# A change to a kernel

A Trainium2 kernel in raw Bass. Each change is traced through the code before it is run; then its result is given, and at the end why.

## The inputs

From the reference program:

~~~python
kernel_name = 'mk_gnn_resnorm_d4_gnn_r32_3a6d0f'
~~~

The reference program's inputs, by name, type and shape:

~~~text
x: float32 [10000, 512]
src: int32 [5000]
dst: int32 [5000]
edge_type_2: int32 [5000]
edge_weight: float32 [5000]
L0_gnn_W1: float32 [512, 256]
L0_gnn_b1: float32 [256]
L0_gnn_W2: float32 [256, 512]
L0_gnn_b2: float32 [512]
L1_gnn_basis1: float32 [30, 512, 512]
L1_gnn_att1: float32 [2, 30]
L1_gnn_gate_w1: float32 [2, 512, 1]
L1_gnn_root1: float32 [512, 512]
L1_gnn_bias1: float32 [512]
L1_gnn_basis2: float32 [30, 512, 512]
L1_gnn_att2: float32 [2, 30]
L1_gnn_gate_w2: float32 [2, 512, 1]
L1_gnn_root2: float32 [512, 512]
L1_gnn_bias2: float32 [512]
L2_gnn_W_qkv: float32 [1536, 512]
L2_gnn_b_qkv: float32 [1536]
L2_gnn_W_ff: float32 [512, 512]
L2_gnn_b_ff: float32 [512]
L3_gnn_W_l: float32 [512, 512]
L3_gnn_W_r: float32 [512, 512]
L3_gnn_b: float32 [512]
~~~

## The kernel

This version passes the check below. Parts that the changes do not touch are left out, as marked.

~~~python
import concourse.bass as bass
from concourse import mybir
from contextlib import ExitStack
F32, F32R, BF16, I32 = mybir.dt.float32, mybir.dt.float32r, mybir.dt.bfloat16, mybir.dt.int32
ALU, ACT, AX = mybir.AluOpType, mybir.ActivationFunctionType, mybir.AxisListType
N, EDGES, DM, DH = 10000, 5000, 512, 256
HEADS, DK = 8, 64
RELATIONS, BASES = 2, 30
NODE_COLS = -(-N // 128)
NODE_SPAN = NODE_COLS * 128
NODE_STEPS = NODE_COLS
ET, EP = 40, 125
D_TILES = -(-EDGES // 128)
# ... lines 14 to 16 left out
def prepare(nc, persist, src, dst, edge_type, edge_weight):
    P = persist
# ... lines 19 to 22 left out
    with ctx:
        def sb(name, shape, dt=F32):
            return ctx.enter_context(nc.sbuf_tensor(name, shape, dt))
        def sem(name):
            return ctx.enter_context(nc.semaphore(name))
        raw_i = sb("raw_i", [ET, 3, EP], I32)
        raw_f = sb("raw_f", [ET, 4, EP])
        edge = sb("edge", [EP, 4, ET])
# ... lines 31 to 56 left out
        table = {d: sb(f"table_{d}", [128, tag[d].cols]) for d in "DS"}
# ... lines 58 to 101 left out
        def _(dve):
# ... lines 103 to 164 left out
            link(nc.vector.tensor_copy(start["D"][:, :], ps_tot["D"][:, 0:NODE_COLS]))
# ... lines 166 to 177 left out
            def advance(d, t, first):
                cols = tag[d].cols
                if first:
                    nc.vector.tensor_copy(table[d][:, :], start[d][:, :]).then_inc(table_step[d], 1)
# ... lines 182 to 185 left out
            def halve(d, t, first):
# ... lines 187 to 189 left out
                nc.vector.tensor_copy(table_hi[d][:, :], table[d][:, :]).then_inc(table_step[d], 1)
# ... lines 191 to 214 left out
            dve.wait_ge(lookup_read["D"], ET)
            dve.wait_ge(lookup_read["S"], ET)
            for d in "DS":
# ... lines 218 to 230 left out
                link(nc.vector.tensor_scalar(value[:, 0, :], edge[:, 0 if d == "D" else 1, :], 1.0, None, ALU.add))
                link(nc.vector.tensor_scalar(value[:, 1, :], edge[:, 3 if d == "D" else 0, :], 1.0, None, ALU.add))
# ... lines 233 to 241 left out
                dve.wait_ge(pe_steps, 6 if d == "D" else 7)
# ... lines 243 to 270 left out
            link(nc.vector.tensor_scalar(mask[:, 0:NODE_COLS], total["D"][:, :], 1.0, None, ALU.max))
# ... lines 272 to 276 left out
            link(nc.vector.tensor_copy(idsT["D"][0:40, :], ps_tot["S"][0:40, 128:256]))
            mark["transposed"] = link(nc.vector.tensor_copy(idsT["S"][:, :], ps_tot["S"][0:41, 256:384]))
            dve.wait_ge(reloaded, 80)
            for n, out in enumerate((P.last_D, P.last_S0, P.last_S1, P.dinv, P.rdeg)):
# ... lines 281 to 301 left out
        def _(pe):
# ... lines 303 to 317 left out
            for d in "DS":
# ... lines 319 to 322 left out
                if d == "D":
# ... lines 324 to 346 left out
            for d in "DS":
                pe.wait_ge(dve_steps, mark["ordering operands " + d])
                if d == "S":
                    pe.wait_ge(dve_steps, mark["sorted D"])
# ... lines 351 to 361 left out
            def weigh(t, begin, end):
                for m in range(3):
                    last = nc.tensor.matmul(ps_edge[:, 0:NODE_COLS], oh_lo["D"][:, bass.ds(t, 1), :].rearrange("p a c -> p (a c)"),
# ... lines 365 to 372 left out
            for n in range(5):
                out = ps_tot["D"][0:NODE_COLS, n * 128:(n + 1) * 128] if n < 4 else ps_tot["S"][0:NODE_COLS, 0:128]
                nc.tensor.transpose(out, node_f[:, n, :], P.ident[:, :])
            nc.tensor.transpose(ps_tot["S"][0:40, 128:256], sorted_f["D"][:, 0, 0:40], P.ident[:, :])
            nc.tensor.transpose(ps_tot["S"][0:41, 256:384], sorted_f["S"][:, 0, 0:41], P.ident[:, :]).then_inc(pe_steps, 1)
        @block.sync
        def _(sp):
# ... lines 380 to 382 left out
            for a, out in ((dst, key_bc["D"]), (src, key_bc["S"]), (edge_type, low_bc)):
# ... lines 384 to 392 left out
            for n in range(5):
                sp.dma_start(col0[:, n:n + 1], pos_dram[n][N - 128:N].rearrange("(p a) -> p a", a=1)).then_inc(reloaded, 16)
# ... lines 395 to 397 left out
def combine_bases(nc, mixed_w, all_att, all_basis):
    QUARTERS = 4
# ... lines 400 to 405 left out
    with ctx:
# ... lines 407 to 431 left out
        def _(act):
            for l in range(2):
                for q in range(QUADS):
                    for c in range(4):
# ... lines 436 to 439 left out
                        nc.scalar.activation(mixed[:, (l * QUADS + q) % 2, 2 * c, :], ps[:, 2 * c % 4, :], ACT.Copy)\
# ... lines 441 to 450 left out
        def _(pe):
            pe.wait_ge(att_loaded, 2 * QUARTERS * RELATIONS * 16)
            for l in range(2):
                for q in range(QUADS):
                    for c in range(4):
                        g = 4 * (l * QUADS + q) + c
                        pe.wait_ge(bases_loaded[c], 16 * (l * QUADS + q + 1))
                        for h in range(GROUPS):
                            if g >= 2:
                                pe.wait_ge(copied_act if h == 0 else copied_dve, g - 1)
                            for j in range(4):
                                col = (4 * h + j) * 512
                                last = nc.tensor.matmul(ps[32 * j:32 * j + 32, (2 * c + h) % 4, :], att[l][:, :],
                                                        bases[:, c, col:col + 512], start=True, stop=True)
                            last.then_inc(mixed_done, 1)
        @block.sync
        def _(sp):
            sp.wait_ge(att_zeroed, 2)
            with nc.allow_non_contiguous_dma(reason="60 coefficients"):
                for l in range(2):
                    for s in range(QUARTERS):
                        for r in range(RELATIONS):
                            col = QUARTERS * r + s
                            sp.dma_start(att[l][s:K:QUARTERS, col:col + 1],
# ... lines 475 to 485 left out
class Ordering:
    def __init__(self, tiles, cols, gather, same_run):
        self.tiles, self.cols, self.gather, self.same_run = tiles, cols, gather, same_run
class Step:
# ... lines 490 to 499 left out
    def back(self, k):
        return Step(self.c - k, self.i)
def pipelined(eng, n, *stages):
    lag = max(l for l, _ in stages)
    head = lag + 4 + (n - lag) % 4
    for j in range(head):
        for l, stage in stages:
            if j >= l:
                stage(Step(j - l))
    with eng.Fori(0, (n - head) // 4) as i:
        for s in range(4):
            for l, stage in stages:
                stage(Step(head + s - l, i))
    for j in range(n, n + lag):
        for l, stage in stages:
            if j - l < n:
                stage(Step(j - l))
PASSES = {"N1": NODE_STEPS, "E1": D_TILES, "N2": NODE_STEPS, "E2": D_TILES, "N3": NODE_STEPS,
          "E3": S_TILES, "N4": NODE_STEPS, "E4": S_TILES, "N5": NODE_STEPS, "E5": D_TILES,
          "E6": D_TILES, "N6": NODE_STEPS, "E7": D_TILES, "N7": NODE_STEPS}
DENSE = ("N1", "N3", "E3", "N4", "E4", "N5", "E5", "E6", "E7", "N7")
TRANSPOSED = ("N1", "E1", "E2", "N3", "E3", "N4", "E4", "N5", "E5", "E6", "E7", "N7")
SCANNED = ("E1", "E2", "E3", "E4", "E6", "E7")
# ... lines 523 to 528 stand in the diff
    def __init__(self, sem, passes, credit=0):
        self.sem, self.credit, self.first, self.last, at = sem, credit, {}, {}, 0
        for p, n in PASSES.items():
            self.first[p] = at
            at += n if p in passes else 0
            self.last[p] = at
    def done(self, p, step):
        return self.sem, step.number(self.credit + self.first[p] + 1)
    def free(self, p, step, depth):
        return self.sem, step.number(self.credit + self.first[p] + 1 - depth)
    def through(self, p):
        return self.sem, self.credit + self.last[p]
class Ring:
    def __init__(self, sems, passes, credit=0):
        self.sems, self.credit, self.first, at = sems, credit, {}, 0
        for p, n in PASSES.items():
# ... lines 545 to 547 left out
    def slot(self, p, step):
        return (self.first[p] + step.c) % 4
    def sem(self, p, step):
        return self.sems[self.slot(p, step)]
    def done(self, p, step):
        return self.sem(p, step), step.quarter(self.first[p])
    def free(self, p, step):
        return self.sem(p, step), step.quarter(self.first[p])
    def through(self, p):
        n = self.first[p] + (PASSES[p] if p in self.passes else 0)
        return [(self.sems[s], self.credit + 16 * len(range(s, n, 4))) for s in range(4)]
def layers_block(nc, P, x, out, par, drams):
    X = drams
    ctx = ExitStack()
    with ctx:
        def sb(name, shape, dt=F32):
            return ctx.enter_context(nc.sbuf_tensor(name, shape, dt))
        def sem(name):
            return ctx.enter_context(nc.semaphore(name))
        rows = sb("rows", [128, 5, 4, DM])
        xin, agg, agg2, res, outs = (rows[:, n, :, :] for n in range(5))
# ... lines 569 to 575 left out
        b1 = sb("b1", [128, DH])
        b2, bias1, bias2, bff, b3 = (sb(n, [128, DM]) for n in ("b2", "bias1", "bias2", "bff", "b3"))
        bqkv = sb("bqkv", [128, 3, DM])
        gate = sb("gate", [128, RELATIONS, DM])
        prod = sb("prod", [128, DM])
        srow = sb("srow", [HEADS, D_TILES * 128])
        scores = sb("scores", [128, 2, HEADS])
        att = sb("att", [HEADS, 2, 128])
        list_col = [sb(f"list_col{n}", [128, 4], I32) for n in range(2)]
        z = sb("z", [128, 4])
        g = sb("g", [128, 4])
        sq = sb("sq", [128, 4])
        rn = sb("rn", [128, 4])
# ... lines 589 to 594 stand in the diff
        pT = ctx.enter_context(nc.psum_tensor("pT", [128, 2, DM], F32))
        pM = ctx.enter_context(nc.psum_tensor("pM", [128, 6, DM], F32))
        loaded = Ring([sem(f"loaded{s}") for s in range(4)], LOADED)
        gathered = Ring([sem(f"gathered{s}") for s in range(4)], GATHERED)
        agg_in = Ring([sem(f"agg_in{s}") for s in range(4)], GATHERS + ("E5",))
# ... lines 600 to 609 stand in the diff
        scanned = Tally(sem("scanned"), SCANNED)
        scaled = Tally(sem("scaled"), ("E1", "E2", "E3", "E4", "E6"))
        gated = Tally(sem("gated"), ("E3", "E4"))
        sigmoid = Tally(sem("sigmoid"), ("E3", "E4"))
        summed = Tally(sem("summed"), ("N2", "N3", "N6"))
        product = Tally(sem("product"), TRANSPOSED, credit=2)
        evacuated = Tally(sem("evacuated"), [p for p in TRANSPOSED if p != "E5"], credit=2)
        added = Tally(sem("added"), ("N2", "N4", "N5"))
        squared = Tally(sem("squared"), ("N3",))
        bounded = Tally(sem("bounded"), ("N3",))
        inv_norm = Tally(sem("inv_norm"), ("N3",))
        silued = Tally(sem("silued"), ("N7",))
        biased = Tally(sem("biased"), ("N7",))
        y_ready = Tally(sem("y_ready"), ("N3", "N5", "N7"))
        bn_done = Tally(sem("bn_done"), NORMED)
        mean_ready = Tally(sem("mean_ready"), NORMED)
        var_ready = Tally(sem("var_ready"), NORMED)
        rstd_ready = Tally(sem("rstd_ready"), NORMED)
        shift_ready = Tally(sem("shift_ready"), NORMED)
        finished = Tally(sem("finished"), ("N2", "N3", "N4", "N5", "N6", "N7"), credit=4)
        scored = Tally(sem("scored"), ("E5",))
        score_T = Tally(sem("score_T"), ("E5",))
        score_kept = Tally(sem("score_kept"), ("E5",))
        qk_added = Tally(sem("qk_added"), ("E5",))
        v_done = Tally(sem("v_done"), ("E5",))
        v_added = Tally(sem("v_added"), ("E5",))
        multiplied = Tally(sem("multiplied"), ("E5",))
        att_cut = Tally(sem("att_cut"), ("E6",))
        att_T = Tally(sem("att_T"), ("E6",))
# ... lines 639 to 645 stand in the diff
        def wait_all(eng, pairs):
            for pair in pairs:
                wait(eng, pair)
        def xin_in(p):
            return loaded if p in LOADED else gathered
        def settle(eng):
            eng.sem_inc(settled, 1)
        def col(table, step):
            return table[:, bass.ds(step.t, 1)]
        def node_rows(array, step):
            return array[N - 128:N, :] if step.i is None and step.c == 0 else \
# ... lines 657 to 665 left out
        WEIGHTS = [("N1", "n", square(par.W1), DM // 128, DH, None),
                   ("E1", "n", square(par.W2), DH // 128, DM, "N1"),
                   ("E3", 0, relation(0, 0), 4, DM, None), ("E3", 1, relation(0, 1), 4, DM, None),
                   ("E3", "n", square(par.root1), 4, DM, "N3"),
                   ("N4", 0, relation(1, 0), 4, DM, "E3"), ("N4", 1, relation(1, 1), 4, DM, "E3"),
                   ("E4", "n", square(par.root2), 4, DM, "N4"),
                   ("N5", 0, square(par.W_qkv[:, 0:DM]), 4, DM, "E4"),
                   ("N5", 1, square(par.W_qkv[:, DM:2 * DM]), 4, DM, "E4"),
                   ("N5", 2, square(par.W_qkv[:, 2 * DM:]), 4, DM, None),
                   ("E5", "n", square(par.W_ff), 4, DM, "N5"),
                   ("N6", 0, square(par.W_l), 4, DM, "E5"), ("N6", 1, square(par.W_r), 4, DM, "E5")]
# ... lines 677 to 680 left out
        def load_weights(sp, p):
            for n, (_, _, source, k, width, _) in weights_before(p):
                if n:
                    sp.wait_ge(w_low, n)
                sp.dma_start(staged[:, 0:k * width].rearrange("p (k n) -> p k n", k=k), source).then_inc(w_loaded, 16)
        def split_weights_high(act, p):
            for n, (_, place, _, k, width, after) in weights_before(p):
                act.wait_ge(w_loaded, 16 * (n + 1))
                if after:
                    wait(act, product.through(after))
                src = staged[:, 0:k * width].rearrange("p (k n) -> p k n", k=k)
                nc.scalar.activation(halves(place)[0][:, 0:k, 0:width], src, ACT.Copy).then_inc(w_high, 1)
        def split_weights_low(dve, p):
            for n, (_, place, _, k, width, after) in weights_before(p):
                dve.wait_ge(w_high, n + 1)
                src = staged[:, 0:k * width].rearrange("p (k n) -> p k n", k=k)
                hi, lo = halves(place)
                nc.vector.tensor_tensor(lo[:, 0:k, 0:width], src, hi[:, 0:k, 0:width].bitcast(F32), ALU.subtract)\
                    .then_inc(w_low, 1)
        XIN_USED = {"N1": transposed, "E1": scaled, "N2": summed, "E2": scaled, "N3": summed, "E3": scaled,
                    "N4": transposed, "E4": scaled, "N5": transposed, "E5": transposed, "E6": scaled,
                    "N6": summed, "E7": transposed, "N7": transposed}
        PT_USED = {p: scanned if p in SCANNED else split for p in TRANSPOSED}
        AGG_USED = {"N2": summed, "N3": summed, "N4": evacuated, "N5": evacuated, "E5": transposed,
                    "N6": summed, "N7": silued}
        OUT_FILLED = {p: evacuated if p in ("N1", "E1", "E2", "E3", "E4", "E6", "E7") else
                      v_added if p == "E5" else finished for p in PASSES}
        STORES = {"N1": X.h, "E1": X.r1, "N2": X.g, "E2": X.r2, "N3": X.x1, "E3": X.r3, "N4": X.hb, "E4": X.r4,
                  "N5": X.x2, "E5": X.v, "E6": X.r5, "N6": X.x3, "E7": X.r6, "N7": out}
        LOADS = {"N1": x, "N2": X.h, "N3": X.g, "N4": X.x1, "N5": X.hb, "E6": X.v, "N6": X.x2, "N7": X.x3}
        STORE_LAG = {p: {"N5": 8, "N7": 9}.get(p, 7) for p in PASSES}
        WIDTH = {p: DH if p in ("N1", "E1", "N2", "E2") else DM for p in PASSES}
        IN_WIDTH = {p: DH if p in ("E1", "N2", "E2", "N3") else DM for p in PASSES}
        NAMES = list(PASSES)
        def before(p, passes):
            return ([q for q in NAMES[:NAMES.index(p)] if q in passes] or [None])[-1]
        block = ctx.enter_context(nc.Block())
        @block.sync
        def _(sp):
            for n, (a, source) in enumerate((
                    (b1, par.b1), (b2, par.b2), (bias1, par.bias1), (bias2, par.bias2), (bff, par.b_ff), (b3, par.b3))):
                sp.dma_start(a[:, :], source.partition_broadcast(128)).then_inc(consts_loaded, 16)
            sp.dma_start(bqkv[:, :, :].rearrange("p a n -> p (a n)"), par.b_qkv.partition_broadcast(128))\
                .then_inc(consts_loaded, 16)
            for p, n in PASSES.items():
                load_weights(sp, p)
                edge = p[0] == "E"
                if p in ("E3", "E4"):
                    if p == "E4":
                        wait(sp, gated.through("E3"))
                    sp.dma_start(gate[:, :, :].rearrange("p a n -> p (a n)"),
                                 par.gate[p == "E4"].rearrange("r d a -> (r d a)").partition_broadcast(128))\
                        .then_inc(consts_loaded, 16)
                if p in LOADS:
                    q = before(p, PASSES)
                    if q:
                        wait(sp, XIN_USED[q].through(q))
                    if p == "E6":
                        sp.wait_ge(softmax, 8)
                    if p != "N1":
                        maker = {"N2": "N1", "N3": "N2", "N4": "N3", "N5": "N4", "E6": "E5", "N6": "N5", "N7": "N6"}[p]
                        wait_all(sp, stored.through(maker))
                def load(step, p=p, edge=edge):
                    if step.c >= 4:
                        wait(sp, XIN_USED[p].free(p, step, 4))
                    at = (edge_rows if edge else node_rows)(LOADS[p], step)
                    s = loaded.slot(p, step)
                    sp.dma_start(xin[:, s, 0:IN_WIDTH[p]], at).then_inc(loaded.sem(p, step), 16)
                def load_residual(step, p=p):
                    s = res_in.slot(p, step)
                    if step.c >= 4:
                        wait(sp, y_ready.free(p, step, 4))
                    source = {"N3": x, "N5": X.x1, "N7": X.x3}[p]
                    sp.dma_start(res[:, s, :], node_rows(source, step)).then_inc(res_in.sem(p, step), 16)
                def store(step, p=p, edge=edge):
                    wait(sp, OUT_FILLED[p].done(p, step))
                    at = (edge_rows if edge else node_rows)(STORES[p], step)
                    sp.dma_start(at, outs[:, stored.slot(p, step), 0:WIDTH[p]]).then_inc(stored.sem(p, step), 16)
                if p in RESIDUAL:
                    q = before(p, RESIDUAL)
                    if q:
                        wait(sp, y_ready.through(q))
                    pipelined(sp, n, (0, load), (RESIDUAL[p], load_residual), (STORE_LAG[p], store))
                elif p in LOADS:
                    pipelined(sp, n, (0, load), (STORE_LAG[p], store))
                else:
                    pipelined(sp, n, (0, store))
            wait_all(sp, stored.through("N7"))
        @block.gpsimd
        def _(pool):
            pool.sem_inc(product.sem, 2)
            pool.sem_inc(evacuated.sem, 2)
            pool.sem_inc(finished.sem, 4)
            for s in range(4):
# ... lines 775 to 785 stand in the diff
                    bounds_check=source.shape[0] - 1, oob_is_err=False).then_inc(ring.sem(p, step), 16)
            for p, n in PASSES.items():
                src_pass = {"E1": "N1", "N2": "E1", "E2": "N2", "N3": "E2", "E3": "N3", "N4": "E3", "E4": "N4",
                            "N5": "E4", "E5": "N5", "N6": "E6", "E7": "N6", "N7": "E7"}.get(p)
                if not src_pass:
                    continue
                wait_all(pool, stored.through(src_pass))
                source = STORES[src_pass]
                edge = p[0] == "E"
                q = before(p, PASSES)
                if edge:
                    wait(pool, XIN_USED[q].through(q))
                qa = before(p, AGG_USED)
# ... lines 799 to 804 stand in the diff
                            settle(pool)
                        side = P.S if p in ("E3", "E4") else P.D
                        gather(p, step, gathered, xin, IN_WIDTH[p], side.gather, source, list_col[0], list_copied)
# ... lines 808 to 830 stand in the diff
                    settle(pool)
                    nc.gpsimd.tensor_scalar(sq[:, s:s + 1], sq[:, s:s + 1], 1e-24, None, ALU.max).then_inc(bounded.sem, 1)
                    wait(pool, bounded.done(p, step))
                    nc.gpsimd.tensor_tensor(rn[:, s:s + 1], sq[:, s:s + 1], half[:, 0:1], ALU.pow).then_inc(inv_norm.sem, 1)
                def inverse_std(step, p=p):
                    s = step.c % 4
                    wait(pool, var_ready.done(p, step))
                    nc.gpsimd.tensor_tensor(rstd[:, s:s + 1], ve[:, s:s + 1], half[:, 0:1], ALU.pow).then_inc(rstd_ready.sem, 1)
                stages = [(0, gathers)]
                if p == "N3":
                    stages += [(4, inverse_norm)]
                if p in NORMED:
                    stages += [({"N3": 6, "N5": 5, "N6": 4, "N7": 6}[p], inverse_std)]
                pipelined(pool, n, *stages)
        @block.tensor
        def _(pe):
            def transpose(p, step, tile, width, bank=None, tell=True):
                s = step.c % 2 if bank is None else bank
                for k in range(width // 128):
                    last = nc.tensor.transpose(pT[:, s, k * 128:(k + 1) * 128], tile[:, k * 128:(k + 1) * 128], P.ident[:, :])
                if tell:
                    last.then_inc(transposed.sem, 1)
            def multiply(dst, hi, lo, w_hi, w_lo, k_tiles, width):
                for k in range(k_tiles):
                    at = slice(k * 128, (k + 1) * 128)
                    nc.tensor.matmul(dst[:, 0:width], hi[:, at], w_hi(k), start=k == 0, stop=False)
                    nc.tensor.matmul(dst[:, 0:width], hi[:, at], w_lo(k), start=False, stop=False)
                    last = nc.tensor.matmul(dst[:, 0:width], lo[:, at], w_hi(k), start=False, stop=k == k_tiles - 1)
                return last
            for p, n in PASSES.items():
                if p not in TRANSPOSED:
                    continue
                q = before(p, TRANSPOSED)
                if q:
                    wait(pe, PT_USED[q].through(q))
                    wait(pe, evacuated.through(q))
# ... lines 867 to 869 left out
                def turn(step, p=p):
                    s4, s2 = step.c % 4, step.c % 2
                    if p in ("N1", "N4", "N5", "N7", "E7"):
                        wait(pe, xin_in(p).done(p, step))
                        tile = xin[:, xin_in(p).slot(p, step), :]
                    elif p == "N3":
# ... lines 876 to 882 left out
                    transpose(p, step, tile, DH if p in ("E1", "E2", "N3") else DM)
                def turn_back(step, p=p):
# ... lines 885 to 887 left out
                    for k in range(DH // 128):
# ... lines 889 to 891 left out
                def dense(step, p=p):
# ... lines 893 to 900 left out
                    elif p in ("E7", "N7"):
                        place = 0 if p == "E7" else 1
                        w_hi, w_lo = (lambda k: we_hi[:, place, k, :]), (lambda k: we_lo[:, place, k, :])
                    else:
                        width = DH if p == "N1" else DM
                        w_hi, w_lo = (lambda k: wn_hi[:, k, 0:width]), (lambda k: wn_lo[:, k, 0:width])
                    multiply(pM[:, s2, :], xT_hi[:, s2, :], xT_lo[:, s2, :], w_hi, w_lo,
                             2 if p == "N3" else 4, DH if p == "N1" else DM).then_inc(product.sem, 1)
                def turn_pair(step, p=p):
                    wait(pe, xin_in(p).done(p, step))
                    wait(pe, agg_in.done(p, step))
                    if step.c >= 1:
                        wait(pe, split.free(p, step, 1))
                    transpose(p, step, xin[:, xin_in(p).slot(p, step), :], DM, 0, False)
                    transpose(p, step, agg[:, agg_in.slot(p, step), :], DM, 1)
# ... lines 916 to 934 left out
                def turn_att(step, p=p):
# ... lines 936 to 939 left out
                    settle(pe)
                    nc.tensor.transpose(pM[:, 4 + s2, 0:HEADS], att[:, s2, :], P.ident[0:HEADS, 0:HEADS])\
                        .then_inc(att_T.sem, 1)
                if p in ("E1", "E2"):
                    pipelined(pe, n, (0, turn), (1, turn_back))
                elif p == "E5":
                    pipelined(pe, n, (0, turn_pair), (1, qkv), (2, turn_scores))
                elif p == "E6":
                    pipelined(pe, n, (0, turn_att), (1, turn), (3, dense))
                elif p in ("E3", "E4", "E7"):
                    pipelined(pe, n, (0, turn), (2, dense))
                else:
                    pipelined(pe, n, (0, turn), (1, dense))
# ... lines 953 to 958 stand in the diff
                    wait(act, product.through(before(p, TRANSPOSED)))
                def take_high(step, p=p):
                    s2 = step.c % 2
                    wait(act, scanned.done(p, step) if p in SCANNED else transposed.done(p, step))
                    wait(act, product.free(p, step, 2))
                    width = DH if p == "N3" else DM
                    source = scan[:, s2, 0:width] if p in SCANNED else pT[:, s2, 0:width]
                    nc.scalar.activation(xT_hi[:, s2, 0:width], source, ACT.Copy).then_inc(high.sem, 1)
                def take_high_pair(step, p=p):
                    s2 = step.c % 2
                    wait(act, transposed.done(p, step))
                    wait(act, product.free(p, step, 2))
                    nc.scalar.activation(xT_hi[:, s2, :], pT[:, 0, :], ACT.Copy)
                    nc.scalar.activation(rT_hi[:, s2, :], pT[:, 1, :], ACT.Copy).then_inc(high.sem, 1)
                def h_out(step, p=p):
                    wait(act, product.done(p, step))
                    wait(act, stored.free(p, step))
                    settle(act)
                    nc.scalar.activation(outs[:, stored.slot(p, step), 0:DH], pM[:, step.c % 2, 0:DH], ACT.Copy,
                                         scale=col(P.dinv, step)).then_inc(evacuated.sem, 1)
                def scale_edge(step, p=p):
# ... lines 980 to 983 left out
                    width = IN_WIDTH[p]
# ... lines 985 to 989 left out
                    else:
                        settle(act)
                        scale = col(P.weights, step)
                    nc.scalar.activation(y[:, s, 0:width], xin[:, xin_in(p).slot(p, step), 0:width], ACT.Copy, scale=scale)\
                        .then_inc(scaled.sem, 1)
                def copy_out(step, p=p):
                    wait(act, product.done(p, step))
                    wait(act, stored.free(p, step))
                    nc.scalar.activation(outs[:, stored.slot(p, step), 0:WIDTH[p]], pM[:, step.c % 2, 0:WIDTH[p]], ACT.Copy)\
                        .then_inc(evacuated.sem, 1)
# ... lines 1000 to 1007 stand in the diff
                    nc.scalar.activation(outs[:, stored.slot(p, step), :], y[:, step.c % 4, :], ACT.Relu)\
                        .then_inc(finished.sem, 1)
                def sum_squares(step, p=p):
                    s = step.c % 4
                    wait(act, evacuated.done(p, step))
                    if step.c >= 1:
                        wait(act, squared.free(p, step, 1))
                    nc.scalar.activation(prod[:, :], y[:, s, :], ACT.Square, accum_out=sq[:, s:s + 1])\
                        .then_inc(squared.sem, 1)
                def silu(step, p=p):
# ... lines 1018 to 1020 left out
                    nc.scalar.activation(scan[:, step.c % 2, :], agg[:, agg_in.slot(p, step), :], ACT.Silu).then_inc(silued.sem, 1)
                def norm_out(step, p=p):
                    s = step.c % 4
                    wait(act, shift_ready.done(p, step))
                    wait(act, stored.free(p, step))
                    nc.scalar.activation(outs[:, stored.slot(p, step), :], y[:, s, :], ACT.Identity,
                                         scale=rstd[:, s:s + 1], bias=nb[:, s:s + 1]).then_inc(finished.sem, 1)
                def keep_scores(step, p=p):
                    wait(act, score_T.done(p, step))
                    settle(act)
                    nc.scalar.activation(srow[:, bass.ds(step.number(0, 128), 128)], pM[0:HEADS, 5, 0:128], ACT.Copy,
                                         scale=float(DK) ** -0.5).then_inc(score_kept.sem, 1)
                def cut_att(step, p=p):
                    if step.c >= 2:
                        wait(act, att_T.free(p, step, 2))
# ... lines 1036 to 1056 stand in the diff
                    nc.scalar.activation(srow[:, :], srow[:, :], ACT.Exp).then_inc(exps, 1)
                    act.wait_ge(softmax, 8)
                elif p == "E6":
                    pipelined(act, n, (0, cut_att), (2, take_high))
                elif p == "N6":
                    pipelined(act, n, (6, norm_out), (0, prefill))
                elif p == "E7":
                    pipelined(act, n, (0, take_high), (3, copy_out))
                elif p == "N7":
                    pipelined(act, n, (0, take_high), (3, silu), (7, norm_out))
        @block.vector
        def _(dve):
            dve.wait_ge(consts_loaded, 7 * 16)
            for p, n in PASSES.items():
                split_weights_low(dve, p)
                dp = DM if p not in ("E1", "E2") else DH
                if p in ("E3", "E4"):
                    type0 = dve.value_load(P.type0_tiles[0:1, 0:1], min_val=0, max_val=S_TILES)
                    dve.wait_ge(consts_loaded, (8 if p == "E3" else 9) * 16)
                def take_low(step, p=p):
                    s2 = step.c % 2
                    wait(dve, high.done(p, step))
                    width = DH if p == "N3" else DM
                    source = scan[:, s2, 0:width] if p in SCANNED else pT[:, s2, 0:width]
                    nc.vector.tensor_tensor(xT_lo[:, s2, 0:width], source, xT_hi[:, s2, 0:width].bitcast(F32),
# ... lines 1082 to 1088 left out
                def run_sums(step, p=p, dp=dp):
                    s2 = step.c % 2
                    side = P.S if p in ("E3", "E4") else P.D
# ... lines 1092 to 1094 left out
                    if step.c >= 2:
                        wait(dve, product.free(p, step, 2) if p in ("E1", "E2") else split.free(p, step, 2))
# ... lines 1097 to 1103 left out
                def sum_rows(step, p=p):
                    s = step.c % 4
                    wait(dve, xin_in(p).done(p, step))
                    wait(dve, agg_in.done(p, step))
                    width = DM if p == "N6" else DH
                    if p == "N3":
                        if step.c >= 2:
                            wait(dve, transposed.free(p, step, 2))
                        into = scan[:, step.c % 2, 0:width]
                    else:
                        wait(dve, finished.free(p, step, 4))
                        into = y[:, s, 0:width]
                    nc.vector.tensor_tensor(into, xin[:, xin_in(p).slot(p, step), 0:width],
                                            agg[:, agg_in.slot(p, step), 0:width], ALU.add).then_inc(summed.sem, 1)
                def scale_rows(step, p=p):
                    s = step.c % 4
                    wait(dve, summed.done(p, step))
                    nc.vector.scalar_tensor_tensor(y[:, s, 0:DH], y[:, s, 0:DH], col(P.dinv, step), b1[:, :],
                                                   ALU.mult, ALU.add).then_inc(added.sem, 1)
                def relu_scaled(step, p=p):
                    wait(dve, added.done(p, step))
                    wait(dve, stored.free(p, step))
                    nc.vector.tensor_scalar(outs[:, stored.slot(p, step), 0:DH], y[:, step.c % 4, 0:DH], 0.0,
                                            col(P.dinv, step), ALU.max, ALU.mult).then_inc(finished.sem, 1)
                def gcn_out(step, p=p):
                    wait(dve, product.done(p, step))
                    wait(dve, finished.free(p, step, 4))
                    nc.vector.scalar_tensor_tensor(y[:, step.c % 4, :], pM[:, step.c % 2, :], col(P.dinv, step), b2[:, :],
                                                   ALU.mult, ALU.add).then_inc(evacuated.sem, 1)
                def normalise(step, p=p):
# ... lines 1134 to 1136 left out
                    nc.vector.scalar_tensor_tensor(y[:, s, :], y[:, s, :], rn[:, s:s + 1], res[:, res_in.slot(p, step), :],
                                                   ALU.mult, ALU.add).then_inc(y_ready.sem, 1)
                def statistics(step, p=p):
                    s = step.c % 4
                    wait(dve, (summed if p == "N6" else y_ready).done(p, step))
                    nc.vector.bn_stats(stats[:, s, :], y[:, s, :]).then_inc(bn_done.sem, 1)
                def variance(step, p=p):
                    s = step.c % 4
                    wait(dve, bn_done.done(p, step))
                    settle(dve)
# ... lines 1147 to 1154 left out
                def dot_gate(step, p=p):
# ... lines 1156 to 1162 left out
                    nc.vector.scalar_tensor_tensor(
                        prod[:, :], xin[:, xin_in(p).slot(p, step), :], 1.0,
                        gate[:, bass.ds(kind, 1), :].rearrange("p a n -> p (a n)"),
                        ALU.mult, ALU.mult, accum_out=z[:, s:s + 1]).then_inc(gated.sem, 1)
                def message_out(step, p=p):
                    wait(dve, product.done(p, step))
                    wait(dve, stored.free(p, step))
                    bias = {"E3": bias1, "E4": bias2, "E6": bff}[p]
                    scale = 1.0 if p == "E6" else col(P.is_type0, step)
                    nc.vector.scalar_tensor_tensor(outs[:, stored.slot(p, step), :], bias[:, :], scale, pM[:, step.c % 2, :],
                                                   ALU.mult, ALU.add).then_inc(evacuated.sem, 1)
                def add_first(step, p=p):
                    wait(dve, product.done(p, step))
                    wait(dve, agg_in.done(p, step))
                    wait(dve, finished.free(p, step, 4))
                    nc.vector.tensor_tensor(y[:, step.c % 4, :], pM[:, step.c % 2, :], agg[:, agg_in.slot(p, step), :],
                                            ALU.add).then_inc(evacuated.sem, 1)
                def add_second(step, p=p):
                    s = step.c % 4
                    wait(dve, evacuated.done(p, step))
                    wait(dve, agg2_in.done(p, step))
                    nc.vector.tensor_tensor(y[:, s, :], y[:, s, :], agg2[:, agg2_in.slot(p, step), :], ALU.add)\
                        .then_inc(added.sem, 1)
                def add_residual(step, p=p):
                    s = step.c % 4
                    wait(dve, added.done(p, step))
                    wait(dve, res_in.done(p, step))
                    nc.vector.tensor_tensor(y[:, s, :], y[:, s, :], res[:, res_in.slot(p, step), :], ALU.add)\
                        .then_inc(y_ready.sem, 1)
                def add_values(step, p=p):
                    wait(dve, v_done.done(p, step))
                    wait(dve, stored.free(p, step))
                    nc.vector.tensor_tensor(outs[:, stored.slot(p, step), :], pM[:, 4, :], bqkv[:, 2, :], ALU.add)\
# ... lines 1196 to 1214 left out
                def weigh_values(step, p=p):
# ... lines 1216 to 1220 left out
                    nc.vector.tensor_tensor(
                        y[:, s, :].rearrange("p (h d) -> p h d", h=HEADS),
                        xin[:, xin_in(p).slot(p, step), :].rearrange("p (h d) -> p h d", h=HEADS),
                        pM[:, 4 + step.c % 2, 0:HEADS].unsqueeze(2).broadcast_to([128, HEADS, DK]), ALU.mult)\
                        .then_inc(scaled.sem, 1)
                def sage_sum(step, p=p):
                    wait(dve, product.done(p, step))
                    wait(dve, agg_in.done(p, step))
                    tile = agg[:, agg_in.slot(p, step), :]
                    nc.vector.scalar_tensor_tensor(tile, tile, col(P.rdeg, step), pM[:, step.c % 2, :],
                                                   ALU.mult, ALU.add).then_inc(evacuated.sem, 1)
                def sage_bias(step, p=p):
                    tile = agg[:, agg_in.slot(p, step), :]
                    wait(dve, evacuated.done(p, step))
                    nc.vector.tensor_tensor(tile, tile, b3[:, :], ALU.add).then_inc(biased.sem, 1)
                def sage_residual(step, p=p):
# ... lines 1237 to 1240 left out
                    nc.vector.tensor_tensor(y[:, s, :], scan[:, step.c % 2, :], res[:, res_in.slot(p, step), :], ALU.add)\
                        .then_inc(y_ready.sem, 1)
                def soft_max(dve):
                    E = D_TILES * 128
# ... lines 1245 to 1247 left out
                    same = P.D.same_run[0:HEADS, :]
                    wait(dve, score_kept.through("E5"))
# ... lines 1250 to 1266 left out
                if p == "N1":
                    pipelined(dve, n, (0, take_low))
                elif p in ("E1", "E2"):
                    pipelined(dve, n, (0, run_sums))
                elif p == "N2":
                    pipelined(dve, n, (0, sum_rows), (1, scale_rows), (2, relu_scaled))
                elif p == "N3":
                    pipelined(dve, n, (4, statistics), (0, sum_rows), (4, variance), (1, take_low), (2, gcn_out), (3, normalise),
                              (5, shift))
                elif p in ("E3", "E4"):
                    pipelined(dve, n, (0, dot_gate), (1, run_sums), (2, take_low), (3, message_out))
                elif p == "N4":
                    pipelined(dve, n, (0, take_low), (1, add_first), (2, add_second))
                elif p == "N5":
                    pipelined(dve, n, (3, statistics), (0, take_low), (3, variance), (2, add_second), (4, shift),
                              (1, add_first), (2, add_residual))
                elif p == "E5":
                    pipelined(dve, n, (0, take_low_pair), (1, add_values), (1, add_qk), (1, multiply_qk), (1, score))
                    soft_max(dve)
                elif p == "E6":
                    pipelined(dve, n, (0, weigh_values), (1, run_sums), (2, take_low), (3, message_out))
                elif p == "N6":
                    pipelined(dve, n, (1, statistics), (3, shift), (1, variance), (0, sum_rows))
                elif p == "E7":
                    pipelined(dve, n, (0, run_sums), (1, take_low))
                elif p == "N7":
                    pipelined(dve, n, (5, statistics), (0, take_low), (5, variance), (1, sage_sum), (6, shift),
                              (4, sage_residual), (2, sage_bias))
def gnn_kernel(nc, x, src, dst, edge_type, edge_weight, par, out):
    ctx = ExitStack()
    with ctx:
        def sb(name, shape, dt=F32):
            return ctx.enter_context(nc.sbuf_tensor(name, shape, dt))
        def dram(name, rows, width):
            return nc.dram_tensor("rows_" + name, [rows, width], F32).ap()
        P = Named()
        P.ident = sb("ident", [128, 128])
        P.D = Ordering(D_TILES, NODE_COLS, sb("gather_D", [128, D_TILES], I32),
                       sb("same_run_D", [128, D_TILES * 128 + 1], BF16))
        P.S = Ordering(S_TILES, 2 * NODE_COLS, sb("gather_S", [128, S_TILES], I32),
                       sb("same_run_S", [128, S_TILES * 128 + 1], BF16))
        P.receivers, P.weights = sb("receivers", [128, D_TILES], I32), sb("weights", [128, D_TILES])
        P.type0_tiles, P.is_type0 = sb("type0_tiles", [128, 1], I32), sb("is_type0", [128, S_TILES])
        P.last_D, P.last_S0, P.last_S1 = (sb(n, [128, NODE_STEPS], I32) for n in ("last_D", "last_S0", "last_S1"))
        P.dinv, P.rdeg = sb("dinv", [128, NODE_STEPS]), sb("rdeg", [128, NODE_STEPS])
        X = Named()
# ... lines 1313 to 1342 left out
    par.root1, par.root2, par.bias1, par.bias2 = (aps[f"L1_gnn_{n}"] for n in ("root1", "root2", "bias1", "bias2"))
# ... lines 1344 to 1348 left out
~~~

## The check

Each version is built for the chip and then run in the instruction-level simulator with its race detector on. The run must end, and the outputs must be finite and agree with the reference within bounds. A version can fail by a data race, a semaphore race, a deadlock, NaN or inf, wrong values, a read of memory that it has not written, or a refusal by the build. The simulator fills memory that was never written with NaN and refuses most reads of bytes that still belong to an earlier tile.

## Change 1, to the kernel above

~~~diff
--- before.py
+++ after.py
@@ -523,6 +523,7 @@
 GATHERS = ("N2", "N3", "N4", "N5", "N6", "N7")
 GATHERED = ("E1", "E2", "E3", "E4", "E5", "E7")
 LOADED = tuple(p for p in PASSES if p not in GATHERED)
+LISTED = ("E1", "N2", "E2", "N4", "N5")
 RESIDUAL = {"N3": 0, "N5": 0, "N7": 2}
 NORMED = ("N3", "N5", "N6", "N7")
 class Tally:
@@ -589,6 +590,7 @@
         stats = sb("stats", [128, 4, 6])
         mv = sb("mv", [128, 4, 2])
         ve = sb("ve", [128, 4])
+        zero = sb("zero", [128, 1])
         half = sb("half", [128, 1])
         rstd = sb("rstd", [128, 4])
         nb = sb("nb", [128, 4])
@@ -600,10 +602,11 @@
         agg2_in = Ring([sem(f"agg2_in{s}") for s in range(4)], ("N4", "N5"))
         res_in = Ring([sem(f"res_in{s}") for s in range(4)], RESIDUAL)
         stored = Ring([sem(f"stored{s}") for s in range(4)], PASSES, credit=16)
-        list_copied = Tally(sem("list_copied"), GATHERS + GATHERED)
-        list_copied2 = Tally(sem("list_copied2"), ("N4", "N5", "E5"))
-        prefilled = Tally(sem("prefilled"), GATHERS)
-        prefilled2 = Tally(sem("prefilled2"), ("N4", "N5"))
+        list_copied = Tally(sem("list_copied"), [p for p in GATHERS + GATHERED if p not in LISTED])
+        list_copied2 = Tally(sem("list_copied2"), ("E5",))
+        listed = Tally(sem("listed"), LISTED)
+        prefilled = Tally(sem("prefilled"), ("N3", "N7"))
+        bias_filled = Tally(sem("bias_filled"), ("N6",))
         transposed = Tally(sem("transposed"), TRANSPOSED)
         high = Tally(sem("high"), DENSE)
         split = Tally(sem("split"), DENSE)
@@ -639,7 +642,7 @@
         softmax = sem("softmax")
         exps = sem("exps")
         w_loaded, w_high, w_low = sem("w_loaded"), sem("w_high"), sem("w_low")
-        consts_loaded, half_set = sem("consts_loaded"), sem("half_set")
+        consts_loaded, half_set, zero_set = sem("consts_loaded"), sem("half_set"), sem("zero_set")
         settled = sem("settled")
         def wait(eng, pair):
             eng.wait_ge(pair[0], pair[1])
@@ -775,11 +778,13 @@
                 pool.sem_inc(stored.sems[s], 16)
             nc.gpsimd.memset(half[:, :], -0.5).then_inc(half_set, 1)
             pool.wait_ge(half_set, 1)
+            nc.gpsimd.memset(zero[:, :], 0.0).then_inc(zero_set, 1)
             def gather(p, step, ring, tile, width, table, source, column, copied):
                 s = ring.slot(p, step)
-                nc.gpsimd.tensor_copy(column[:, s:s + 1], col(table, step)).then_inc(copied.sem, 1)
-                wait(pool, copied.done(p, step))
-                settle(pool)
+                if p not in LISTED:
+                    nc.gpsimd.tensor_copy(column[:, s:s + 1], col(table, step)).then_inc(copied.sem, 1)
+                    wait(pool, copied.done(p, step))
+                    settle(pool)
                 pool.indirect_dma_start(
                     out=tile[:, s, 0:width], out_offset=None, in_=source,
                     in_offset=bass.IndirectOffsetOnAxis(ap=column[:, s:s + 1], axis=0),
@@ -799,6 +804,17 @@
                 if p in AGG_USED and qa:
                     wait(pool, AGG_USED[qa].through(qa))
                 def gathers(step, p=p, source=source, edge=edge):
+                    if p in LISTED:
+                        wait(pool, listed.done(p, step))
+                        settle(pool)
+                        if edge:
+                            gather(p, step, gathered, xin, DH, P.D.gather, source, list_col[0], None)
+                        elif p == "N2":
+                            gather(p, step, agg_in, agg, DH, P.last_D, source, list_col[0], None)
+                        else:
+                            gather(p, step, agg_in, agg, DM, P.last_S0, source, list_col[0], None)
+                            gather(p, step, agg2_in, agg2, DM, P.last_S1, source, list_col[1], None)
+                        return
                     if edge:
                         if step.c >= 4:
                             wait(pool, XIN_USED[p].free(p, step, 4))
@@ -808,23 +824,15 @@
                         if p == "E5":
                             gather(p, step, agg_in, agg, DM, P.receivers, source, list_col[1], list_copied2)
                         return
-                    width = DH if p in ("N2", "N3") else DM
-                    if p in ("N2", "N3", "N7"):
+                    width = DH if p == "N3" else DM
+                    if p in ("N3", "N7"):
                         if step.c >= 4:
                             wait(pool, AGG_USED[p].free(p, step, 4))
                             settle(pool)
                         nc.gpsimd.memset(agg[:, agg_in.slot(p, step), 0:width], 0.0).then_inc(prefilled.sem, 1)
-                    wait(pool, prefilled.done(p, step))
+                    wait(pool, (prefilled if p in ("N3", "N7") else bias_filled).done(p, step))
                     settle(pool)
-                    gather(p, step, agg_in, agg, width, P.last_S0 if p in ("N4", "N5") else P.last_D, source, list_col[0], list_copied)
-                    if p in ("N4", "N5"):
-                        if step.c >= 4 or p == "N5":
-                            wait(pool, added.free(p, step, 4) if step.c >= 4 else added.through("N4"))
-                            settle(pool)
-                        nc.gpsimd.memset(agg2[:, agg2_in.slot(p, step), :], 0.0).then_inc(prefilled2.sem, 1)
-                        wait(pool, prefilled2.done(p, step))
-                        settle(pool)
-                        gather(p, step, agg2_in, agg2, DM, P.last_S1, source, list_col[1], list_copied2)
+                    gather(p, step, agg_in, agg, width, P.last_D, source, list_col[0], list_copied)
                 def inverse_norm(step, p=p):
                     s = step.c % 4
                     wait(pool, squared.done(p, step))
@@ -953,6 +961,7 @@
         @block.scalar
         def _(act):
             act.wait_ge(consts_loaded, 7 * 16)
+            act.wait_ge(zero_set, 1)
             for p, n in PASSES.items():
                 split_weights_high(act, p)
                 if p in DENSE and p != "N1":
@@ -1000,8 +1009,32 @@
                 def prefill(step, p=p):
                     if step.c >= 4:
                         wait(act, AGG_USED[p].free(p, step, 4))
-                    bias = {"N4": bias1, "N5": bias2, "N6": bff}[p]
-                    nc.scalar.activation(agg[:, agg_in.slot(p, step), :], bias[:, :], ACT.Copy).then_inc(prefilled.sem, 1)
+                    nc.scalar.activation(agg[:, agg_in.slot(p, step), :], bff[:, :], ACT.Copy).then_inc(bias_filled.sem, 1)
+                def list_edges(step, p=p):
+                    if step.c >= 4:
+                        wait(act, gathered.done(p, step.back(4)))
+                        wait(act, XIN_USED[p].free(p, step, 4))
+                    settle(act)
+                    s = gathered.slot(p, step)
+                    nc.scalar.activation(list_col[0][:, s:s + 1], col(P.D.gather, step), ACT.Copy).then_inc(listed.sem, 1)
+                def list_nodes(step, p=p):
+                    s = agg_in.slot(p, step)
+                    if step.c >= 4:
+                        wait(act, agg_in.done(p, step.back(4)))
+                        wait(act, AGG_USED[p].free(p, step, 4))
+                    if p == "N2":
+                        nc.scalar.activation(agg[:, s, 0:DH], zero[:, 0:1].broadcast_to([128, DH]), ACT.Copy)
+                    else:
+                        if step.c >= 4:
+                            wait(act, agg2_in.done(p, step.back(4)))
+                        nc.scalar.activation(agg[:, s, :], (bias1 if p == "N4" else bias2)[:, :], ACT.Copy)
+                        if step.c >= 4:
+                            wait(act, added.free(p, step, 4))
+                        nc.scalar.activation(agg2[:, agg2_in.slot(p, step), :], zero[:, 0:1].broadcast_to([128, DM]), ACT.Copy)
+                        nc.scalar.activation(list_col[1][:, agg2_in.slot(p, step):agg2_in.slot(p, step) + 1],
+                                             col(P.last_S1, step), ACT.Copy)
+                    nc.scalar.activation(list_col[0][:, s:s + 1], col(P.last_D if p == "N2" else P.last_S0, step), ACT.Copy)\
+                        .then_inc(listed.sem, 1)
                 def relu_out(step, p=p):
                     wait(act, added.done(p, step))
                     wait(act, stored.free(p, step))
@@ -1036,21 +1069,33 @@
                         settle(act)
                     nc.scalar.activation(att[:, step.c % 2, :], srow[:, bass.ds(step.number(0, 128), 128)], ACT.Copy)\
                         .then_inc(att_cut.sem, 1)
-                if p in ("N4", "N5", "N6"):
+                if p in ("N2", "N4", "N5", "N6") and before(p, AGG_USED):
                     qa = before(p, AGG_USED)
                     wait(act, AGG_USED[qa].through(qa))
+                    wait_all(act, agg_in.through(qa))
+                if p == "N5":
+                    wait(act, added.through("N4"))
+                    wait_all(act, agg2_in.through("N4"))
+                if p in LISTED:
+                    wait_all(act, gathered.through(p if p[0] == "N" else before(p, GATHERED) or "N1"))
+                    wait_all(act, agg_in.through(before(p, PASSES)))
+                if p in ("E1", "E2"):
+                    q = before(p, PASSES)
+                    wait(act, XIN_USED[q].through(q))
                 if p == "N1":
                     pipelined(act, n, (0, take_high), (2, h_out))
                 elif p in ("E1", "E2"):
-                    pipelined(act, n, (0, scale_edge), (2, copy_out))
+                    pipelined(act, n, (0, list_edges), (2, scale_edge), (4, copy_out))
+                elif p == "N2":
+                    pipelined(act, n, (0, list_nodes))
                 elif p == "N3":
                     pipelined(act, n, (6, norm_out), (0, take_high), (2, sum_squares))
                 elif p in ("E3", "E4"):
                     pipelined(act, n, (0, scale_edge), (1, take_high))
                 elif p == "N4":
-                    pipelined(act, n, (0, prefill), (2, take_high), (5, relu_out))
+                    pipelined(act, n, (0, list_nodes), (2, take_high), (5, relu_out))
                 elif p == "N5":
-                    pipelined(act, n, (0, prefill), (2, take_high), (7, norm_out))
+                    pipelined(act, n, (0, list_nodes), (2, take_high), (7, norm_out))
                 elif p == "E5":
                     pipelined(act, n, (0, take_high_pair), (2, keep_scores))
                     act.wait_ge(softmax, 4)
~~~

### Trace

1. Hunks in the diff's order.
 - `LISTED = ("E1", "N2", "E2", "N4", "N5")` is new.
 - `zero` [128,1] F32 in SBUF is new (4 bytes per partition).
 - Tallies: `list_copied` shrinks to the unlisted passes, `list_copied2` to E5, `prefilled` to N3 and N7; `listed` and `bias_filled` are new; `prefilled2` goes.
 - Semaphore `zero_set` is new.
 - Pool: memset of `zero`; `gather` skips its column copy for listed passes.
 - Pool `gathers`: for listed passes it waits `listed.done` and only issues DMAs; the memsets of `agg2` (N4, N5) and of `agg` (N2) go.
 - ACT: a wait on `zero_set`; `prefill` only fills with `bff`; `list_edges` and `list_nodes` are new and write `list_col`, `agg`, `agg2`.
 - ACT schedule: pass-start waits; E1/E2 lags become 0, 2, 4; N2 gets `list_nodes`; N4/N5 use `list_nodes` at lag 0.

2. `zero`: Pool writes it with `memset(zero[:, :], 0.0).then_inc(zero_set, 1)`. The only reader is ACT, behind `act.wait_ge(zero_set, 1)`. Its read is a step-0 broadcast of an SBUF operand. This closes.

3. Tallies. N3 and N7 still use `prefilled`, and N6 uses `bias_filled`, filled by ACT's `prefill`. `list_copied` keeps E3, N3, E4, E5, E7, N6, N7, exactly the passes that still run the copy. `first` offsets count only member passes, so the increments and thresholds agree.

4. Is an int32 list copied by ACT damaged? The Trainium skill gives ScalarE as fp32 internally, so integers below 2^24 are held. Row numbers stay within 10000 nodes and 5120 edge slots. What value marks an absent row in `last_*` is in lines left out; no failure is read from that.

5. E1 on ACT. `pipelined(act, n, (0, list_edges), (2, scale_edge), (4, copy_out))`, n = 40, head = 4+4+0 = 8. At trip 4, `list_edges(4)` waits for gathered of step 0 and `scaled.free(4)`, that is scaled of step 0. `scale_edge(0)` was issued in ACT trip 2, so ACT's own increment comes first. Pool issued gather 0 after listed step 0. Then `scale_edge(2)` and `copy_out(0)`: the product of step 0 comes from PE `turn_back(0)` in PE trip 1, behind `turn(1)`, which needs `scale_edge(1)` from ACT trip 3. Satisfied. A middle trip j needs scaled j-4, issued at j-2, and product j-4 behind scaled j-3, issued at j-1. Satisfied to the last. The printed lines hold no cycle here.

6. E1 reuse of the column: slot 0 of `list_col[0]` is rewritten at step 4 after `gathered.done(p, step.back(4))`, a full 16 count. The skill says only the full 16 means the data has landed, so the DMA is finished with its list. `xin` slot 0 is refilled after `listed` step 4, which ACT issues after its scaled wait. Ordered.

7. N2: ACT does only `list_nodes`. Trips 0 to 3 have no inner waits; the pass start has `gathered.through("N2")`, 160 per slot for the 40 steps of E1. Trip 4 waits for agg_in of step 0 and `summed` of step 0, made by DVE `sum_rows(0)`, which needs loaded `xin`, agg_in and `finished` with credit 4. None needs ACT. The unmarked fill of `agg` precedes the marked list copy on the same ACT queue, which is strict FIFO by the skill. Does the later increment cover the earlier write? The skill attaches an update to its own instruction's completion and warns of in-flight overlap between neighbouring instructions on one engine. The skill does not state the point for two ACT writes; `take_high_pair` relies on the same pattern, so it stays a small doubt.

8. E2 repeats E1 with `gathered.through("E1")` and `agg_in.through("N2")`. `before("E2", PASSES)` is N2 with `summed`. Closes. N3 and E3 use the unlisted path; Pool's first list copies follow `stored.through(src_pass)`, and the stored results follow from the earlier gathers.

9. N4 on ACT: `pipelined(act, n, (0, list_nodes), (2, take_high), (5, relu_out))`. Queue by trip:
 - trip 0: list_nodes(0)
 - trip 1: list_nodes(1)
 - trip 2: list_nodes(2), take_high(0)
 - trip 3: list_nodes(3), take_high(1)
 - trip 4: list_nodes(4), take_high(2)
 `head` is at least lag + 4 = 9, so trip 4 is in the unrolled head.

10. `list_nodes(4)` waits, in order: `agg_in.done` of step 0, `AGG_USED["N4"]` = `evacuated.free(4)` (step 0), `agg2_in.done` of step 0, then `wait(act, added.free(p, step, 4))`. `free` uses `credit + first + 1 - depth`, so with c = 4, depth 4 the threshold is first + 1: `added` of step 0 must be done.

11. Can `evacuated` of step 0 arrive? DVE runs `(0, take_low), (1, add_first), (2, add_second)`. `add_first(0)` is in DVE trip 1, behind `take_low(1)`, which waits `high.done` of step 1. `take_high(1)` was issued in ACT trip 3. PE `dense(0)` is in PE trip 1. Satisfied, which is why the old `prefill` at lag 0 worked with the evacuated wait alone.

12. Can `added` of step 0 arrive? `add_second(0)` is in DVE trip 2, whose order is take_low(2), add_first(1), add_second(0). `take_low(2)` starts with `wait(dve, high.done(p, step))`, step 2. `high` for step 2 is incremented only by `take_high(2)`, which stands in ACT trip 4 after `list_nodes(4)`. The cycle is ACT list_nodes(4) → added 0 → DVE behind take_low(2) → high 2 → ACT take_high(2) → behind list_nodes(4).

13. Could another increment release it? In N4 `added` is raised only by `add_second`; its members are N2, N4, N5, with no credit, and N2's 79 are already counted in `first`. `high` has no credit. A wait on ACT's sequencer holds all later ACT instructions, and DVE's likewise. The old code put the `added` wait on Pool before the `agg2` memset, where it held neither `take_high` nor anything that `add_second(0)` needed. The cycle therefore holds on every schedule.

14. N5 would meet the same cycle: `take_low` at lag 0 precedes `add_second` at lag 2 on DVE, and ACT has `take_high` at lag 2 behind `list_nodes` at lag 0. It is not reached. N6's `bias_filled` path is like before.

15. Weighing. The passes up to E3 show only the small doubts of steps 4 and 7. The cycle in N4 at trip 4 is certain: ACT waits for `added` of step 0 while DVE waits for `high` of step 2. The forecast is a hang in N4.

Verdict before the run: it deadlocks (chance of passing: 3 in 100).

### Result

The version deadlocked.

~~~text
DeadlockException: Deadlock detected!
simulate(): machine quiescent with 9 timeline(s) still parked — deadlock:
  Core 0: ACT waits for DVE, DVE waits for ACT.
  The program has branches, so an instruction said to be still to come may never run.
  Core 0: ACT is stuck at I-10060 (Activation, kernel.py:1033): added (Sem168) is 79 and must be >= 80. DVE I-12587 (TensorTensor, kernel.py:1229) would add 1, but comes 4 instructions after I-12580, where DVE is stuck; 25 more instructions would add to it.
  Core 0: DVE is stuck at I-12580 (TensorTensor, kernel.py:1126): high (Sem159) is 201 and must be >= 202. ACT I-10065 (Activation, kernel.py:975) would add 1, but comes 4 instructions after I-10060, where ACT is stuck; 87 more instructions would add to it.
  Core 0: SP is stuck at I-2068 (DMACopy, kernel.py:761): finished (Sem180) is 162 and must be >= 163. ACT I-10079 (Activation, kernel.py:1041) would add 1, but comes 13 instructions after I-10060, where ACT is stuck; 59 more instructions would add to it.
  Core 0: PE is stuck at I-6329 (EventSemaphore, just before kernel.py:864): split (Sem160) is 201 and must be >= 202. DVE I-12580 (TensorTensor, kernel.py:1126) would add 1, but DVE is stuck at it; 87 more instructions would add to it.
  Core 0: PL is stuck at I-3750 (EventSemaphore, just before kernel.py:788): listed (Sem155)
~~~

## Trying a fix

Step 12 found this fault: ACT at I-10060 sees added 79 where 80 is due, DVE at I-12580 high 201 where 202 is due. With DVE's order kept, take_high(2) must precede the `added` wait of list_nodes(4). Exchanging the two stages supplies that and keeps the fills on ACT; N5 has the same slip and is mended too.

~~~diff
--- before.py
+++ after.py
@@ -1094,7 +1094,7 @@
                     pipelined(act, n, (0, scale_edge), (1, take_high))
                 elif p == "N4":
-                    pipelined(act, n, (0, list_nodes), (2, take_high), (5, relu_out))
+                    pipelined(act, n, (2, take_high), (0, list_nodes), (5, relu_out))
                 elif p == "N5":
-                    pipelined(act, n, (0, list_nodes), (2, take_high), (7, norm_out))
+                    pipelined(act, n, (2, take_high), (0, list_nodes), (7, norm_out))
                 elif p == "E5":
                     pipelined(act, n, (0, take_high_pair), (2, keep_scores))
~~~

In trip j, take_high(j-2) needs the transpose of j-2 and the product of j-4, neither of which needs list_nodes(j). DVE can then pass take_low(j-2) and raise added for j-4. In N5, finished for j-8 comes from ACT trip j-1, so add_first(j-4) is not held either. No count or space changes. The remaining risk is a race or a wrong value after N4 that the hang hid, such as the int32 copies through ACT. Chance of passing: 84 in 100.

The patched version passed the check.

The run confirms the exchange in N4 and N5 together, in the simulator alone, as the patched version was not run on a chip. It cures the cycle and keeps the waits of `list_nodes` and the fills on ACT. Given up is some freedom: the `agg` fill of step j now also stands behind `take_high(j-2)`, which that fill alone does not need. N5's exchange was not tested alone. No further place shows the slip.

## Why change 1 failed

The deciding rule comes from the code and the message: each engine passes its own waits in order, so an awaited increment must not depend on something that the waiting engine issues later. Before the change the `added` wait stood on Pool, before the `agg2` memset, where it held back nothing that `add_second(0)` needed. A chip would hang too, since the Trainium skill gives ScalarE and VectorE strict FIFO queues and names unsatisfiable waits as a cause of hangs.

The trace in hindsight. The forecast was right, and steps 10 to 12 decided it. Two slips do not touch the verdict. Step 4 bounds the row numbers by 5120 edge slots, but the `last_S0` and `last_S1` lists of N4 and N5 index the S side, whose 41 tiles hold 41 × 128 = 5248 slots, still far below 2^24. Step 7's "None needs ACT" is also too broad: `agg_in` of step 0 needs the list that ACT's own `list_nodes(0)` made, but that is issued in trip 0, before the wait of trip 4, so no cycle follows. Step 14's N5 cycle has the same stage order but was never reached; the patched version exchanges the stages there too. Step 5 rested partly on left-out PE lines (`turn` and `turn_back` in E1), and step 4 left the absent-row value open. The failing run came through E1 to E3 without a stop. The patched version keeps the unmarked `agg` fill of step 7 and the list copies on ACT, so its pass settles those doubts for the simulator only.

To carry over. When a wait moves to another engine, unroll that engine and every engine on the way to the awaited increment, for a buffer at its first reuse, and check that the increment does not depend on something the waiting engine issues after the wait, in the same trip or a later one.
